# A change to a kernel

A Trainium2 kernel in raw Bass. Each change is traced through the code before it is run; then its result is given, and at the end why.

## The inputs

From the reference program:

~~~python
kernel_name = 'mk_gps_d1_gnn_r8_762b44'
~~~

The reference program's inputs, by name, type and shape:

~~~text
x: float32 [6250, 256]
src: int32 [100000]
dst: int32 [100000]
L0_gnn_fc1_w: float32 [256, 256]
L0_gnn_attn_l1: float32 [8, 32]
L0_gnn_attn_r1: float32 [8, 32]
L0_gnn_bias1: float32 [256]
L0_gnn_fc2_w: float32 [256, 256]
L0_gnn_attn_l2: float32 [1, 256]
L0_gnn_attn_r2: float32 [1, 256]
L0_gnn_bias2: float32 [256]
L0_gnn_wb0: float32 [256, 256]
L0_gnn_bb0: float32 [256]
L0_gnn_wb1: float32 [256, 512]
L0_gnn_bb1: float32 [256]
L0_mix_w_qkv: float32 [256, 768]
L0_mix_b_qkv: float32 [768]
L0_mix_norm_g: float32 [256]
L0_mix_norm_b: float32 [256]
L0_mix_w_fc1: float32 [256, 768]
L0_mix_b_fc1: float32 [768]
L0_mix_w_fc2: float32 [768, 256]
L0_mix_b_fc2: float32 [256]
L0_ffn_gate_w: float32 [256, 8]
L0_ffn_gate_b: float32 [8]
L0_ffn_w1: float32 [8, 256, 1024]
L0_ffn_b1: float32 [8, 1024]
L0_ffn_w2: float32 [8, 1024, 256]
L0_ffn_b2: float32 [8, 256]
~~~

## The kernel

This version passes the check below. Parts that the changes do not touch are left out, as marked.

~~~python
from contextlib import ExitStack
import concourse.bass as bass
from concourse import mybir
# ... lines 4 to 9 stand in the diff
P = 128
N, D = 6250, 256
NODES_T = 125
NT = N // NODES_T
E = 100000
ET = -(-E // P)
ROWS = 112
RT = 7
ET_PAD = ROWS * RT
# ... lines 19 to 25 stand in the diff
H1, D1 = 8, 32
BIG = 1e30
PAD_DST = 1000000
EPS = 1e-5
HIDDEN = 3 * D
# ... lines 31 to 34 left out
assert NODES_T * NT == N and ET + NT - 1 <= BATCHES * GROUP and ET < ET_PAD and CAP <= SLOTS and BATCHES % UNROLL == 0
class Memory:
    pass
class Chain:
    def __init__(self, eng, sem, turn=0, per_turn=0, base=0):
        self.eng, self.sem, self.turn, self.per_turn, self.base, self.n = eng, sem, turn, per_turn, base, 0
    def done(self, ins):
        ins.then_inc(self.sem, 1)
        self.n += 1
        return self.n
    def wait(self, n=None):
        n = self.n if n is None else n
        self.eng.wait_ge(self.sem, self.turn * self.per_turn + (self.base + n))
# ... lines 48 to 57 left out
def build_steps(nc, m):
    with ExitStack() as scope:
        ei = sb(nc, scope, "ei", [ROWS, RT, ROW_E], I32)
# ... lines 61 to 70 left out
        edge_i = sb(nc, scope, "edge_i", [P, RT], I32)
        node_t = sb(nc, scope, "node_t", [P, RT])
        node_i = sb(nc, scope, "node_i", [P, RT], I32)
# ... lines 74 to 91 left out
        stored = m.sem("step_tables_stored")
        turned = m.sem("steps_turned")
        copied = m.sem("steps_copied")
        own = m.sem("steps_dve")
# ... lines 96 to 98 left out
        with nc.Block() as block:
            @block.gpsimd
            def _(pool):
# ... lines 102 to 106 left out
                pool.affine_select(out=m.ident[:, :], in_=m.ident[:, :], compare_op=ALU.not_equal, fill=1.0,
# ... lines 108 to 126 left out
            def _(sp):
# ... lines 128 to 140 left out
                rest = E - (E // P) * P
                row = E // P - (RT - 1) * ROWS
                sp.dma_start(ei[0:1, 0, P + 1:ROW_E], m.dst[0:WIN - 1].rearrange("(a b) -> a b", a=1)).then_inc(loaded, 16)
                sp.dma_start(ei[row:row + 1, RT - 1, 0:rest], m.src[E - rest:E].rearrange("(a b) -> a b", a=1)
                             ).then_inc(loaded, 16)
                sp.dma_start(ei[row:row + 1, RT - 1, P:P + 1 + rest],
                             m.dst[E - rest - 1:E].rearrange("(a b) -> a b", a=1)).then_inc(loaded, 16)
                n_loads += 3
                sp.wait_ge(own, 1)
# ... lines 150 to 153 left out
                sp.dma_start(fin_b[:, :], m.last_step.rearrange("(a b) -> a b", a=1).to_broadcast([P, ET_PAD])
                             ).then_inc(fin_moved, 16)
                sp.wait_ge(tiles_known, 1)
                sp.dma_start(m.step_node.rearrange("(c p) -> p c", p=P), node_i[:, :]).then_inc(stored, 16)
                sp.wait_ge(flags_made, 1)
                whole = STEPS // P
                part = STEPS - whole * P
                for k, t in ((None, dl), (0, flag), (1, flag)):
                    there = m.step_dl if k is None else m.step_flags[k]
                    here = t if k is None else t[:, k]
                    sp.dma_start(there[0:whole * P].rearrange("(c p) e -> p c e", p=P),
                                 here[:, 0:whole, :]).then_inc(stored, 16)
                    sp.dma_start(there[whole * P:STEPS], here[0:part, whole, :]).then_inc(stored, 16)
                sp.dma_start(m.step_cont.rearrange("(c p) -> p c", p=P), cont[:, :]).then_inc(stored, 16)
# ... lines 168 to 174 stand in the diff
                me = Chain(dve, own)
                dve.wait_ge(loaded, 16 * n_loads)
                me.done(dve.tensor_copy(ef[:, :, :], ei[:, :, :]))
                me.wait()
                dve.wait_ge(consts, 8)
                me.done(dve.tensor_scalar(last[:, :], ef[:, :, ROW_E - 2], float(N - 1), None, ALU.min))
                me.wait()
                for t in range(RT):
                    me.done(dve.tensor_scalar(junk[0:ROWS, 0:NT - 1], bounds[0:ROWS, :], last[:, t:t + 1], None,
                                              ALU.is_le, ALU.add, accum_out=crossed[:, t:t + 1]))
                    me.wait()
                dve.tensor_tensor(fin[:, :], crossed[:, :], tile_no[:, :], ALU.add).then_inc(fin_ready, 1)
                dve.wait_ge(fin_moved, 32)
                for c in range(RT):
                    me.done(dve.tensor_scalar(junk[:, :], fin_b[:, :], step_no[:, c:c + 1], None,
                                              ALU.is_lt, ALU.add, accum_out=edge_t[:, c:c + 1]))
                    me.wait()
                me.done(dve.tensor_tensor(node_t[:, :], step_no[:, :], edge_t[:, :], ALU.subtract))
# ... lines 193 to 196 left out
                me.done(dve.tensor_scalar(base[:, :], node_t[:, :], float(NODES_T), None, ALU.mult))
# ... lines 198 to 201 left out
                for c in range(RT):
                    me.done(dve.tensor_scalar(dl[:, c, :], rows[:, c, P + 1:ROW_E - 1], base[:, c:c + 1], None,
                                              ALU.subtract))
# ... lines 205 to 209 left out
                me.done(dve.scalar_tensor_tensor(valid[:, :, :], dl[:, :, :], float(NODES_T - 1), ge[:, :, :],
                                                 ALU.is_le, ALU.mult))
                me.wait()
                for k in range(2):
                    me.done(dve.scalar_tensor_tensor(flag[:, k], edge[:, k], -BIG, valid[:, :, :],
                                                     ALU.mult, ALU.mult))
                me.done(dve.tensor_scalar(flag[:, 2], valid[:, :, :], 2 * BIG, -BIG, ALU.mult, ALU.add))
                me.done(dve.tensor_scalar(ge[:, :, 0], edge[:, 0, :, 0], -1.0, 1.0, ALU.mult, ALU.add))
                me.wait()
                me.done(dve.tensor_tensor(ge[:, :, 0], ge[:, :, 0], valid[:, :, 0], ALU.mult))
                me.wait()
                me.done(dve.scalar_tensor_tensor(cont[:, :], dl[:, :, 0], 1.0, ge[:, :, 0], ALU.add, ALU.mult))
                me.wait()
                dve.tensor_scalar(cont[:, :], cont[:, :], -1.0, None, ALU.add).then_inc(flags_made, 1)
                for q in range(3 * RT):
                    c = q // 3
                    w = min(P, STEPS - c * P)
# ... lines 227 to 230 left out
            def _(pe):
# ... lines 232 to 234 left out
                for q in range(3 * RT):
                    c = q // 3
                    w = min(P, STEPS - c * P)
# ... lines 238 to 241 left out
def fold_weights(nc, m):
    with ExitStack() as scope:
# ... lines 244 to 247 left out
        head_of = sb(nc, scope, "head_of", [P, 2, H1])
        mask = sb(nc, scope, "mask", [P, 2, H1])
        spread = sb(nc, scope, "spread", [P, 2, 2 * H1 + 2])
# ... lines 251 to 256 left out
        own = m.sem("weights_dve")
        folded = m.sem("weights_folded")
# ... lines 259 to 270 left out
        with nc.Block() as block:
            @block.sync
            def _(sp):
                nonlocal loads
                def load(to, frm):
                    nonlocal loads
                    sp.dma_start(to, frm).then_inc(loaded, 16)
                    loads += 1
                for k, name in enumerate(["L0_gnn_fc1_w", "L0_gnn_wb0", "L0_gnn_fc2_w"]):
                    load(raw[:, :, k * D:k * D + D], m.io[name].rearrange("(r p) c -> p r c", p=P))
                load(raw[:, :, 3 * D:5 * D], m.io["L0_gnn_wb1"].rearrange("(r p) c -> p r c", p=P))
                load(wqkv[:, :, :], m.io["L0_mix_w_qkv"].rearrange("(r p) c -> p r c", p=P))
                for k, name in enumerate(["L0_gnn_attn_l1", "L0_gnn_attn_r1", "L0_gnn_attn_l2", "L0_gnn_attn_r2"]):
                    load(att[:, :, k], m.io[name].rearrange("h d -> (h d)").rearrange("(r p) -> p r", p=P))
# ... lines 285 to 300 left out
            def _(pe):
# ... lines 302 to 306 left out
                pe.wait_ge(folded, 1)
# ... lines 308 to 312 left out
                ins.then_inc(folded, 1)
            @block.vector
            def _(dve):
# ... lines 316 to 329 left out
                dve.sem_inc(folded, 1)
# ... lines 331 to 333 left out
                dve.wait_ge(folded, 2)
# ... lines 335 to 339 left out
def project_nodes(nc, m):
    with ExitStack() as scope:
# ... lines 342 to 349 left out
        pT = [ps(nc, scope, f"pT{k}") for k in range(2)]
# ... lines 351 to 364 left out
        own = m.sem("proj_dve")
        base_ready = m.sem("proj_base")
        with nc.Block() as block:
# ... lines 368 to 388 left out
            def _(pool):
                pool.memset(xn[:, :, D:D + 1], 1.0).then_inc(base_ready, 1)
                for u in range(2):
                    pool.memset(stage[:, u, 0:H1 * (D1 + 1)], 1.0).then_inc(base_ready, 1)
# ... lines 393 to 396 left out
            def _(dve):
# ... lines 398 to 402 left out
                with nc.vector.Fori(0, NT // 2) as i:
                    me = Chain(dve, own, i, 8)
                    for u in range(2):
# ... lines 406 to 411 left out
                        dve.tensor_scalar(mv[:, 0, 1:2], mv[:, 1, 1:2], EPS, None, ALU.add).then_inc(var_ready, 1)
# ... lines 413 to 450 left out
            def _(act):
                with nc.scalar.Fori(0, NT // 2) as i:
                    for u in range(2):
                        t = i * 2 + u
                        act.wait_ge(xT_done, t + 1)
                        act.copy(xT[:, u].rearrange("p c n -> p (c n)"), pT[u][:, 0:2 * NODES_T]).then_inc(xT_ready, 1)
                        act.wait_ge(proj_done, t + 1)
                        act.copy(stage[:, u, 0:H1 * (D1 + 1)].rearrange("p (h c) -> p h c", h=H1)[:, :, 0:D1],
                                 pA[u][0:NODES_T, 0:D].rearrange("p (h c) -> p h c", h=H1)).then_inc(m.act_own, 1)
                        act.copy(stage[:, u, H1 * (D1 + 1):], pA[u][0:NODES_T, D:D + H1]).then_inc(m.act_own, 1)
                        act.copy(m.er1[:, bass.ds(t, 1), :], pA[u][0:NODES_T, D + H1:D + 2 * H1].rearrange("p (a h) -> p a h", a=1)).then_inc(m.act_own, 1)
                        act.copy(skip[:, u].rearrange("p k d -> p (k d)"), pZ[u][0:NODES_T, :]).then_inc(m.act_own, 1)
# ... lines 463 to 470 left out
def mixer_attention(nc, m):
    with ExitStack() as scope:
# ... lines 473 to 485 left out
        own = m.sem("mix_dve")
# ... lines 487 to 492 left out
        with nc.Block() as block:
# ... lines 494 to 503 left out
            def _(pe):
# ... lines 505 to 507 left out
                pe.wait_ge(own, 1)
# ... lines 509 to 514 left out
                pe.wait_ge(own, 2)
                pe.matmul(pb[3][0:1, 0:D], nrow[:, :], bv, start=False, stop=True).then_inc(pe_done, 1)
                pe.wait_ge(own, 5)
# ... lines 518 to 590 left out
def mixer(nc, m):
    W = 2 * NODES_T
    with ExitStack() as scope:
# ... lines 594 to 621 left out
        own = m.sem("mixer_dve")
# ... lines 623 to 629 left out
        with nc.Block() as block:
            @block.sync
            def _(sp):
                def turn(p, u, i):
                    at = bass.ds(p * W, W)
                    sp.wait_ge(used, p + 1)
                    sp.dma_start(xn[:, u], m.xn_d[at, :].rearrange("(k p) d -> p k d", p=NODES_T)).then_inc(inn[u], 16)
                    sp.dma_start(xT[:, u], m.xT_d[bass.ds(p * 2 * P, 2 * P), :].rearrange("(k p) d -> p k d", p=P)
                                 ).then_inc(inn[u], 16)
                both(nc.sync, turn)
            @block.gpsimd
            def _(pool):
                def turn(p, u, i):
                    pool.wait_ge(var_ready, p + 1)
                    pool.tensor_tensor(rstd[:, :], var[:, :], m.half[0:NODES_T, :].to_broadcast([NODES_T, 2]), ALU.pow).then_inc(rstd_ready, 1)
                both(nc.gpsimd, turn)
            @block.vector
            def _(dve):
# ... lines 648 to 650 left out
                def turn(p, u, i):
                    me = Chain(dve, own, p, 10)
                    dve.wait_ge(xf_done, p + 1)
                    me.done(dve.tensor_tensor(r[:, u].rearrange("p k d -> p (k d)"), xn[:, u].rearrange("p k d -> p (k d)"),
                                              pX[0:NODES_T, :], ALU.add))
# ... lines 656 to 663 left out
                    me.done(dve.tensor_scalar(var[:, :], mv[:, :, 1], EPS, None, ALU.add))
# ... lines 665 to 667 left out
                    for k in range(2):
                        me.done(dve.tensor_scalar(hn[:, k, :], r[:, u, k, :], mv[:, k, 0:1], rstd[:, k:k + 1],
                                                  ALU.subtract, ALU.mult))
# ... lines 671 to 674 left out
                    me.done(dve.tensor_tensor(o[:, u].rearrange("p k d -> p (k d)"), r[:, u].rearrange("p k d -> p (k d)"),
                                              pY[0:NODES_T, :], ALU.add))
# ... lines 677 to 680 left out
                both(nc.vector, turn)
            @block.tensor
            def _(pe):
                def turn(p, u, i):
                    pe.wait_ge(inn[u], 32 * i + 32)
                    for k in range(2):
                        at = pX[0:NODES_T, k * D:k * D + D]
                        for c in range(2):
                            pe.matmul(at, xT[:, u, k, c * NODES_T:(c + 1) * NODES_T], m.wx[:, c, :], start=(c == 0), stop=False)
                        ins = pe.matmul(at, m.ones[0:1, 0:NODES_T], m.brow[:, 3, :], start=False, stop=True)
                    ins.then_inc(xf_done, 1)
                    pe.wait_ge(hn_ready, p + 1)
                    for c in range(2):
                        for k in range(2):
                            ins = pe.transpose(pH[:, c * W + k * NODES_T:c * W + (k + 1) * NODES_T],
                                               hn[:, k, c * P:c * P + P], m.ident[0:NODES_T, 0:NODES_T])
                    ins.then_inc(hT_done, 1)
                    pe.wait_ge(hT_ready, p + 1)
                    for q in range(6):
                        if q >= 4:
                            pe.wait_ge(gelu_done, p * 6 + (q - 3))
                        for c in range(2):
                            ins = pe.matmul(pF[q % 4][:, 0:W], m.wf1[:, c, q * P:q * P + P], hT[:, c, :],
                                            start=(c == 0), stop=(c == 1))
                        ins.then_inc(fc1_done, 1)
                    pe.wait_ge(gelu_done, p * 6 + 6)
                    for k in range(2):
                        at = pY[0:NODES_T, k * D:k * D + D]
                        for q in range(6):
                            pe.matmul(at, gT[:, q, k * NODES_T:(k + 1) * NODES_T], m.wf2[:, q, :], start=(q == 0), stop=False)
                        ins = pe.matmul(at, m.ones[0:1, 0:NODES_T], m.brow[:, 2, :], start=False, stop=True)
                    ins.then_inc(fc2_done, 1)
                both(nc.tensor, turn)
            @block.scalar
            def _(act):
                def turn(p, u, i):
                    act.wait_ge(hT_done, p + 1)
                    act.copy(hT[:, :, :].rearrange("p c n -> p (c n)"), pH[:, 0:2 * W]).then_inc(hT_ready, 1)
                    for q in range(6):
                        act.wait_ge(fc1_done, p * 6 + (q + 1))
                        act.activation(gT[:, q, :], pF[q % 4][:, 0:W], ACT.Gelu, bias=m.b1col[:, q:q + 1]
                                       ).then_inc(gelu_done, 1)
                    act.wait_ge(out_ready, p + 1)
                    act.dma_start(m.mix_d[bass.ds(p * W, W), :].rearrange("(k p) d -> p k d", p=NODES_T), o[:, u]
                                  ).then_inc(sent[u], 16)
                both(nc.scalar, turn)
                act.wait_ge(sent[0], 16 * (pairs - pairs // 2) + 16)
                act.wait_ge(sent[1], 16 * (pairs // 2) + 16)
def convolve(nc, m, name, heads, width, table, er, acc, degree):
    H, C = heads, width + 1
    W = H * C + (1 if degree else 0)
    ROW = H * C + H
    folded = H == 1
    with ExitStack() as scope:
        def t(n, shape, dt=F32):
            return sb(nc, scope, f"{name}_{n}", shape, dt)
        idx = t("idx", [P, UNROLL, GROUP], I32)
# ... lines 738 to 746 stand in the diff
        bw = t("bw", [H, GE])
        carry = t("carry", [H, 1])
        fall = t("fall", [H, 1])
        ln_scale = t("ln_scale", [H, NODES_T])
        scale = t("scale", [NODES_T, H])
        ex = t("ex", [P, GROUP, H])
        wr = t("wr", [P, GROUP, W]) if not folded else None
        pE = ps(nc, scope, f"{name}_pE")
        pT = ps(nc, scope, f"{name}_pT", (P, GE))
# ... lines 756 to 758 left out
        loaded = [s(f"flags_in{u}") for u in range(2)]
        gathered = [s(f"rows_in{u}") for u in range(UNROLL)]
        idx_ready, rows_used, scans_done = s("idx_ready"), s("rows_used"), s("scans_done")
        hotT_ready, er_ready, er_done = s("hotT_ready"), s("er_ready"), s("er_done")
# ... lines 763 to 781 stand in the diff
                    for k in range(2):
# ... lines 783 to 790 stand in the diff
                    pool.wait_ge(rows_used, n + 1)
                    pool.sem_inc(m.hold, 1)
                    pool.tensor_copy(idx[:, u, :], m.idx_all[:, bass.ds(n * GROUP, GROUP)]).then_inc(idx_ready, 1)
                    pool.wait_ge(idx_ready, n + 1)
# ... lines 795 to 798 left out
                            in_offset=bass.IndirectOffsetOnAxis(ap=idx[:, u, k:k + 1].bitcast(U32), axis=0),
                        ).then_inc(gathered[u], 16)
                gather(0, 0)
                turns(nc.gpsimd, lambda b, u, i: gather(b + 1, (u + 1) % UNROLL))
# ... lines 803 to 828 stand in the diff
                def one_hot_edges(me, n, par):
                    if not folded:
                        me.done(dve.tensor_tensor(hot[:, par],
                                                  m.dl_all[:, bass.ds(n * GROUP, GROUP)].rearrange("p (k a) -> p k a", a=1)
                                                  .to_broadcast([P, GROUP, NODES_T]),
                                                  m.iota[:, :].rearrange("p (a n) -> p a n", a=1)
                                                  .to_broadcast([P, GROUP, NODES_T]), ALU.is_equal))
                def edge_logits(me, n, q, fill):
                    dve.wait_ge(er_done, n + 1)
# ... lines 838 to 868 stand in the diff
                            ins = dve.tensor_scalar(hot[:, 0, k, :], m.iota[:, :], m.dl_all[:, bass.ds(b * GROUP + k, 1)],
                                                    ex[:, k, :], ALU.is_equal, ALU.mult)
                            ins.then_inc(wr_ready, 1)
                    else:
                        dve.tensor_tensor(wr[:, :, 0:H * C].rearrange("p k (h c) -> p k h c", h=H),
                                          rows[:, u, :, 0:H * C].rearrange("p k (h c) -> p k h c", h=H),
# ... lines 875 to 928 stand in the diff
                turns(nc.vector, turn)
            @block.tensor
            def _(pe):
                def spread_er(n, par):
# ... lines 933 to 940 stand in the diff
                    for k in range(GROUP):
# ... lines 942 to 948 stand in the diff
                    ins.then_inc(c_back, 1)
                    pe.wait_ge(sel_ready, n + 1)
                    pe.matmul(pE[0:NODES_T, 256:256 + H], ln_scale[:, :], m.ident[0:H, 0:H], start=True, stop=True
                              ).then_inc(sel_done, 1)
                def sum_step(b, u, k):
                    if folded:
                        pe.wait_ge(wr_ready, b * GROUP + (k + 1))
                    elif k == 0:
                        pe.wait_ge(wr_ready, b + 1)
                    pe.wait_ge(add_done, b * GROUP + (k + 1))
                    pe.matmul(pA[k % 4][0:NODES_T, 0:W], hot[:, 0 if folded else u % 2, k, :],
                              rows[:, u, k, 0:C] if folded else wr[:, k, :], start=True, stop=True).then_inc(agg_done, 1)
                spread_er(0, 0)
                turn_logits(0)
                turn_max(0)
# ... lines 964 to 973 stand in the diff
def finish_first(nc, m):
    with ExitStack() as scope:
        z0 = sb(nc, scope, "z0", [NODES_T, 2, D])
        z1 = sb(nc, scope, "z1", [NODES_T, 2, D])
        inv = sb(nc, scope, "inv", [NODES_T, NT, H1])
# ... lines 979 to 982 left out
        pT = [ps(nc, scope, f"qT{k}") for k in range(2)]
# ... lines 984 to 989 left out
        own, ones_in = m.sem("finish_first_dve"), m.sem("second_ones")
        with nc.Block() as block:
# ... lines 992 to 1013 left out
            def _(dve):
                start = Chain(dve, own)
# ... lines 1016 to 1018 left out
                acc = m.acc[:, :, :]
                start.done(dve.tensor_scalar(inv[:, :, :], acc[:, :, 0:H1 * C1].rearrange("p t (h c) -> p t h c", h=H1)[:, :, :, D1],
                                             1e-30, None, ALU.max))
                start.done(dve.tensor_scalar(m.norm[:, :], acc[:, :, H1 * C1], 1.0, None, ALU.max))
# ... lines 1023 to 1026 left out
                with nc.vector.Fori(0, NT // 2) as i:
                    me = Chain(dve, own, i, 10, start.n)
                    for u in range(2):
                        t = i * 2 + u
                        dve.wait_ge(inn[u], 32 * i + 32)
                        me.done(dve.tensor_tensor(
                            h[:, u, :].rearrange("p (h c) -> p h c", h=H1),
                            m.acc[:, bass.ds(t, 1), 0:H1 * C1].rearrange("p a (h c) -> p (a h) c", h=H1)[:, :, 0:D1],
                            inv[:, bass.ds(t, 1), :].rearrange("p a h -> p h a").to_broadcast([NODES_T, H1, D1]), ALU.mult))
                        me.done(dve.scalar_tensor_tensor(z0[:, u, :], z0[:, u, :], m.norm[:, bass.ds(t, 1)],
                                                         m.bias_b[0:NODES_T, 0, :], ALU.mult, ALU.add))
                        me.wait()
                        me.done(dve.tensor_tensor(h[:, u, :], h[:, u, :], z0[:, u, :], ALU.add))
# ... lines 1040 to 1045 left out
                        me.done(dve.tensor_tensor(z1n[:, u, :], z1[:, u, :], pZ[u][0:NODES_T, 0:D], ALU.add))
# ... lines 1047 to 1051 left out
            def _(pe):
                with nc.tensor.Fori(0, NT // 2) as i:
                    for u in range(2):
                        t = i * 2 + u
                        pe.wait_ge(h_ready, t + 1)
                        for c in range(2):
                            ins = pe.transpose(pT[u][:, c * NODES_T:(c + 1) * NODES_T], h[:, u, c * P:c * P + P],
# ... lines 1059 to 1067 left out
            def _(act):
                act.wait_ge(ones_in, 1)
                with nc.scalar.Fori(0, NT // 2) as i:
                    for u in range(2):
                        t = i * 2 + u
                        act.wait_ge(hT_done, t + 1)
                        act.copy(hT[:, :, :].rearrange("p c n -> p (c n)"), pT[u][:, 0:2 * NODES_T]).then_inc(hT_ready, 1)
                        act.wait_ge(proj_done, t + 1)
                        act.wait_ge(sent[u], 32 * i + 32)
                        act.copy(stage[:, u, 0:D], pA[u][0:NODES_T, 0:D]).then_inc(m.act_own2, 1)
                        act.copy(stage[:, u, C2:C2 + 1], pA[u][0:NODES_T, D:D + 1]).then_inc(m.act_own2, 1)
                        act.copy(m.er2[:, bass.ds(t, 1), :], pA[u][0:NODES_T, D + 1:D + 2].rearrange("p (a h) -> p a h", a=1)).then_inc(m.act_own2, 1)
                        act.wait_ge(m.act_own2, t * 3 + 3)
                        act.sem_inc(m.second_copied2, 1)
def route(nc, m):
    with ExitStack() as scope:
# ... lines 1084 to 1098 left out
        before = sb(nc, scope, "before", [NODES_T, NT, EXPERTS])
# ... lines 1100 to 1107 left out
        pT = ps(nc, scope, "rT")
# ... lines 1109 to 1113 left out
        xT_done, xT_ready, gate_done, own = s("route_xT_done"), s("route_xT_ready"), s("gate_done"), s("route_dve")
# ... lines 1115 to 1118 left out
        with nc.Block() as block:
# ... lines 1120 to 1213 left out
            def _(act):
                with nc.scalar.Fori(0, NT) as t:
                    act.wait_ge(xT_done, t + 1)
                    act.copy(xT[:, :, :].rearrange("p c n -> p (c n)"), pT[:, 0:2 * NODES_T]).then_inc(xT_ready, 1)
        wide = [NODES_T, NT, EXPERTS]
        rep = lambda a: a.rearrange("p (t a) -> p t a", a=1).to_broadcast(wide)
        with nc.Block() as block:
# ... lines 1221 to 1282 left out
            def _(act):
                act.wait_ge(hot_ready, 1)
                act.activation(logit[:, :, :], logit[:, :, :], ACT.Exp).then_inc(exp_done, 1)
# ... lines 1286 to 1309 left out
def experts(nc, m):
# ... lines 1311 to 1313 left out
    with ExitStack() as scope:
# ... lines 1315 to 1322 left out
        pT = [ps(nc, scope, f"eT{k}") for k in range(2)]
# ... lines 1324 to 1333 left out
        def turns(eng, body):
            with eng.Fori(0, EXPERTS // 2) as i:
                for v in range(2):
                    for u in range(2):
                        body(i * 4 + (v * 2 + u), v, u, i, i * 2 + v)
        with nc.Block() as block:
            @block.sync
            def _(sp):
                def turn(n, v, u, i, e):
                    if u == 0:
                        sp.wait_ge(w_used, e + 1)
                        sp.dma_start(w1[:, v], m.w1_flat[bass.ds(e * D, D), :].rearrange("(r p) f -> p r f", p=P)).then_inc(w_in[v], 16)
                        sp.dma_start(w2[:, v], m.w2_flat[bass.ds(e * FF, FF), :].rearrange("(q p) d -> p q d", p=P)).then_inc(w_in[v], 16)
                        sp.dma_start(b1[:, v], m.io["L0_ffn_b1"][bass.ds(e, 1), :].rearrange("a (q p) -> p (a q)", p=P)).then_inc(w_in[v], 16)
                        sp.dma_start(b2[:, v, :], m.io["L0_ffn_b2"][bass.ds(e, 1), :]).then_inc(w_in[v], 16)
                    sp.wait_ge(x_used, n + 1)
                    sp.dma_start(xr[:, u], m.xbuf[bass.ds(n * W, W), :].rearrange("(k p) d -> p k d", p=NODES_T)).then_inc(x_in[u], 16)
                turns(nc.sync, turn)
            @block.tensor
            def _(pe):
                def turn(n, v, u, i, e):
                    pe.wait_ge(x_in[u], 32 * i + (16 * v + 16))
                    for c in range(2):
                        for k in range(HT):
                            ins = pe.transpose(pT[c][:, k * NODES_T:(k + 1) * NODES_T], xr[:, u, k, c * P:c * P + P],
                                               m.ident[0:NODES_T, 0:NODES_T])
                    ins.then_inc(xT_done, 1)
                    pe.wait_ge(w_in[v], 64 * i + 64)
                    pe.wait_ge(xT_ready, n + 1)
                    for q in range(FQ):
                        if q >= 4:
                            pe.wait_ge(h_ready if q % 2 == 0 else h_act, n * (FQ // 2) + (q - 4) // 2 + 1)
                        for c in range(2):
                            ins = pe.matmul(pF[q % 4][:, 0:W], w1[:, v, c, q * P:q * P + P], xT[:, c, :],
                                            start=(c == 0), stop=(c == 1))
                        ins.then_inc(fc1_done, 1)
                    pe.wait_ge(h_ready, n * (FQ // 2) + FQ // 2)
                    pe.wait_ge(h_act, n * (FQ // 2) + FQ // 2)
                    for k in range(HT):
                        pe.wait_ge(y_ready, n * HT + (k + 1))
                        at = pY[k % 2][0:NODES_T, 0:D]
                        for q in range(FQ):
                            pe.matmul(at, hT[:, q, k * NODES_T:(k + 1) * NODES_T], w2[:, v, q, :], start=(q == 0), stop=False)
                        ins = pe.matmul(at, m.ones[0:1, 0:NODES_T], b2[:, v, :], start=False, stop=True)
                        ins.then_inc(fc2_done, 1)
                turns(nc.tensor, turn)
            @block.scalar
            def _(act):
                def turn(n, v, u, i, e):
                    act.wait_ge(xT_done, n + 1)
                    act.copy(xT[:, 0, :], pT[0][:, 0:W]).then_inc(m.xTe_own, 1)
                    act.copy(xT[:, 1, :], pT[1][:, 0:W]).then_inc(m.xTe_own, 1)
                    act.wait_ge(m.xTe_own, n * 2 + 2)
                    act.sem_inc(xT_ready, 1)
                    for q in range(1, FQ, 2):
                        act.wait_ge(fc1_done, n * FQ + (q + 1))
                        act.activation(hT[:, q, :], pF[q % 4][:, 0:W], ACT.Relu, bias=b1[:, v, q:q + 1]).then_inc(h_act, 1)
                    act.wait_ge(y_ready, n * HT + (HT + 2))
                    act.dma_start(m.ybuf[bass.ds(n * W, W), :].rearrange("(k p) d -> p k d", p=NODES_T), y[:, u]).then_inc(sent[u], 16)
# ... lines 1393 to 1396 left out
            def _(dve):
                for given, k in ((w_used, 2), (x_used, 2), (y_ready, 2), (sent[0], 16), (sent[1], 16)):
                    dve.sem_inc(given, k)
                def turn(n, v, u, i, e):
                    for q in range(0, FQ, 2):
                        dve.wait_ge(fc1_done, n * FQ + (q + 1))
                        dve.tensor_scalar(hT[:, q, :], pF[q % 4][:, 0:W], b1[:, v, q:q + 1], 0.0, ALU.add, ALU.max).then_inc(h_ready, 1)
                    dve.sem_inc(x_used, 1)
                    dve.wait_ge(sent[u], 32 * i + (16 * v + 16))
                    for k in range(HT):
                        dve.wait_ge(fc2_done, n * HT + (k + 1))
                        dve.tensor_copy(y[:, u, k, :], pY[k % 2][0:NODES_T, 0:D]).then_inc(y_ready, 1)
                    if u == 1:
                        dve.sem_inc(w_used, 1)
                turns(nc.vector, turn)
def combine(nc, m, out):
    K = 10
    with ExitStack() as scope:
        at = sb(nc, scope, "read10", [NODES_T, K], I32)
# ... lines 1416 to 1421 left out
        moved, y_in, x_in, done, own, sent = s("read_moved"), s("y_in"), s("x2_in"), s("combined"), s("combine_dve"), s("out_sent")
        lims = s("limits")
        with nc.Block() as block:
# ... lines 1425 to 1450 left out
            def _(dve):
# ... lines 1452 to 1454 left out
                with nc.vector.Fori(0, NT // K) as i:
                    me = Chain(dve, own, i, 9 + K)
                    dve.wait_ge(y_in, 16 * K * i + 16 * K)
                    for k in range(K):
                        me.done(dve.tensor_scalar(yr[:, k, :], yr[:, k, :], m.prob[:, bass.ds(i * K + k, 1)], None, ALU.mult))
# ... lines 1460 to 1471 left out
                    me.done(dve.tensor_tensor(x2[:, :, :], x2[:, :, :], r[:, :, :], ALU.add))
# ... lines 1473 to 1478 left out
ROW1, ROW2 = H1 * C1 + H1, C2 + 1
def gps_layer(nc, io, out):
    with ExitStack() as ctx:
# ... lines 1482 to 1500 left out
        m.step_dl = dram("step_dl", [STEPS, P])
        m.step_flags = dram("step_flags", [2, STEPS, P])
        m.step_node = dram("step_node", [RT * P], I32)
# ... lines 1504 to 1509 left out
        m.xbuf = dram("xbuf", [XROWS, D])
        m.ybuf = dram("ybuf", [EXPERTS * SLOTS, D])
        t = lambda name, shape, dt=F32: sb(nc, ctx, name, shape, dt)
        m.ident, m.ones, m.lane, m.iota = t("ident", [P, P]), t("ones", [P, P]), t("lane", [P, 1]), t("iota", [P, NODES_T])
# ... lines 1514 to 1520 stand in the diff
        m.er1, m.er2 = t("er1", [NODES_T, NT, H1]), t("er2", [NODES_T, NT, 1])
        m.brow, m.bias_b = t("brow", [1, 6, D]), t("bias_b", [P, 2, D])
        m.gate_w, m.gate_bb = t("gate_w", [P, 2, EXPERTS]), t("gate_bb", [P, EXPERTS])
        m.prob, m.read_at, m.slot10 = t("prob", [NODES_T, NT]), t("read_at", [NODES_T, NT], I32), t("slot10", [NODES_T, 10], I32)
# ... lines 1525 to 1545 left out
        with ExitStack() as conv:
            m.acc = sb(nc, conv, "acc", [NODES_T, NT, H1 * C1 + 1])
            phase(convolve, "conv1", H1, D1, m.tab1, m.er1, m.acc, True)
            phase(finish_first)
            phase(convolve, "conv2", 1, D, m.tab2, m.er2, m.acc, False)
# ... lines 1551 to 1573 left out
~~~

## The check

Each version is built for the chip and then run in the instruction-level simulator with its race detector on. The run must end, and the outputs must be finite and agree with the reference within bounds. A version can fail by a data race, a semaphore race, a deadlock, NaN or inf, wrong values, a read of memory that it has not written, or a refusal by the build. The simulator fills memory that was never written with NaN and refuses most reads of bytes that still belong to an earlier tile.

## Change 1, to the kernel above

~~~diff
--- before.py
+++ after.py
@@ -4,6 +4,7 @@
 F32 = mybir.dt.float32
 I32 = mybir.dt.int32
 U32 = mybir.dt.uint32
+BF16 = mybir.dt.bfloat16
 ALU = mybir.AluOpType
 ACT = mybir.ActivationFunctionType
 AX = mybir.AxisListType.X
@@ -19,7 +20,7 @@
 GROUP = 8
 BATCHES = 104
 UNROLL = 4
-STEPS = (BATCHES + 1) * GROUP
+STEPS = (BATCHES + 2) * GROUP
 GE = GROUP * P
 WIN = P + 2
 ROW_E = P + WIN
@@ -168,7 +169,7 @@
                 sp.wait_ge(stored, 16 * 8)
                 sp.dma_start(m.node_tab[:, :], m.step_node[0:STEPS].rearrange("(a b) -> a b", a=1)).then_inc(stored, 16)
                 sp.dma_start(m.cont_dl[:, :], bass.AP(tensor=m.step_cont.tensor, offset=0,
-                                                      ap=[[0, H1], [GROUP, BATCHES + 1]])).then_inc(stored, 16)
+                                                      ap=[[0, H1], [GROUP, BATCHES + 2]])).then_inc(stored, 16)
                 sp.wait_ge(stored, 16 * 10)
             @block.vector
             def _(dve):
@@ -738,9 +739,11 @@
         rows = t("rows", [P, UNROLL, GROUP, ROW])
         dl_b = t("dl_b", [NODES_T, 2, GE])
         flags = t("flags", [H, 2, 2, GE])
-        hotT = t("hotT", [NODES_T, GE])
+        hotT = t("hotT", [NODES_T, GE], BF16)
         hot = t("hot", [P, 2, GROUP, NODES_T])
-        er_s = t("er_s", [NODES_T, 2, GROUP, H])
+        parts = t("parts", [NODES_T, NT, 3, H], BF16)
+        rest = t("rest", [NODES_T, 2, NT, H])
+        er_s = t("er_s", [NODES_T, 2, GROUP, 3, H], BF16)
         z = t("z", [P, GROUP, H])
         lz = t("lz", [P, GROUP, H])
         fw = t("fw", [H, GE])
@@ -763,19 +766,18 @@
         lz_ready, lzT_done, c_back = s("lz_ready"), s("lzT_done"), s("c_back")
         sel_ready, sel_done, scale_ready = s("sel_ready"), s("sel_done"), s("scale_ready")
         t_ready, ex_ready, wr_ready = s("t_ready"), s("ex_ready"), s("wr_ready")
-        agg_done, add_done, own, er_used = s("agg_done"), s("add_done"), s("own"), s("er_used")
+        agg_done, add_done, own, parts_ready = s("agg_done"), s("add_done"), s("own"), s("parts_ready")
         def turns(eng, body):
             with eng.Fori(0, BATCHES // UNROLL) as i:
                 for u in range(UNROLL):
                     body(i * UNROLL + u, u, i)
-        def after(u, i, ring):
-            n = u + 1
+        def after(u, i, ring, ahead=1):
+            n = u + ahead
             return n % ring, i * (UNROLL // ring) + n // ring
         with nc.Block() as block:
             @block.sync
             def _(sp):
                 def load(n, u):
-                    sp.wait_ge(scans_done, n + 1)
                     sp.dma_start(dl_b[:, u, :],
                                  m.step_dl[bass.ds(n * GROUP, GROUP), :].rearrange("(a s) e -> a (s e)", a=1)
                                  .to_broadcast([NODES_T, GE])).then_inc(loaded[u], 16)
@@ -783,8 +785,12 @@
                         sp.dma_start(flags[:, u, k, :],
                                      m.step_flags[k, bass.ds(n * GROUP, GROUP), :].rearrange("(a s) e -> a (s e)", a=1)
                                      .to_broadcast([H, GE])).then_inc(loaded[u], 16)
+                def turn(b, u, i):
+                    sp.wait_ge(scans_done, b + 1)
+                    load(b + 2, u % 2)
                 load(0, 0)
-                turns(nc.sync, lambda b, u, i: load(b + 1, (u + 1) % 2))
+                load(1, 1)
+                turns(nc.sync, turn)
             @block.gpsimd
             def _(pool):
                 def gather(n, u):
@@ -803,26 +809,31 @@
             @block.scalar
             def _(act):
                 regs = [act.alloc_register(f"{name}_act{k}") for k in range(UNROLL * GROUP)]
-                def begin(n, par, lot):
-                    act.wait_ge(er_used, n + 1)
+                def take_er(par, lot):
                     for k in range(GROUP):
                         j = act.snap(lot[k], min_val=0, max_val=NT - 1)
-                        act.copy(er_s[:, par, k:k + 1, :], er[:, bass.ds(j, 1), :]).then_inc(er_ready, 1)
+                        act.copy(er_s[:, par, k:k + 1].rearrange("p a c h -> p a (c h)"),
+                                 parts[:, bass.ds(j, 1)].rearrange("p a c h -> p a (c h)")).then_inc(er_ready, 1)
+                def exps(n):
+                    act.wait_ge(sel_done, n + 1)
+                    act.activation(scale[:, :], pE[0:NODES_T, 256:256 + H], ACT.Exp).then_inc(scale_ready, 1)
                     act.wait_ge(t_ready, n + 1)
                     act.activation(ex[:, :, :], z[:, :, :], ACT.Exp).then_inc(ex_ready, 1)
-                    act.wait_ge(sel_done, n + 1)
-                    act.activation(scale[:, :], pE[0:NODES_T, 256:256 + H], ACT.Exp).then_inc(scale_ready, 1)
                 def turn(b, u, i):
                     if u == 0:
-                        act.load(regs, m.node_tab[0:1, bass.ds(i * (UNROLL * GROUP) + GROUP, UNROLL * GROUP)])
-                    begin(b + 1, (u + 1) % 2, regs[u * GROUP:(u + 1) * GROUP])
-                act.load(regs[0:GROUP], m.node_tab[0:1, 0:GROUP])
-                begin(0, 0, regs[0:GROUP])
+                        act.load(regs, m.node_tab[0:1, bass.ds(i * (UNROLL * GROUP) + 2 * GROUP, UNROLL * GROUP)])
+                    exps(b + 1)
+                    take_er(u % 2, regs[u * GROUP:(u + 1) * GROUP])
+                act.wait_ge(parts_ready, 1)
+                act.load(regs[0:2 * GROUP], m.node_tab[0:1, 0:2 * GROUP])
+                take_er(0, regs[0:GROUP])
+                exps(0)
+                take_er(1, regs[GROUP:2 * GROUP])
                 turns(nc.scalar, turn)
             @block.vector
             def _(dve):
                 regs = [dve.alloc_register(f"{name}_dve{k}") for k in range(UNROLL * GROUP)]
-                def one_hot_nodes(me, n, par, fill):
+                def one_hot_nodes(n, par, fill):
                     dve.wait_ge(loaded[par], fill * 48 + 48)
                     dve.tensor_scalar(hotT[:, :], dl_b[:, par, :], m.lane[0:NODES_T, :], None, ALU.is_equal
                                       ).then_inc(hotT_ready, 1)
@@ -838,31 +849,41 @@
                     dve.wait_ge(gathered[q], fill * (16 * GROUP) + 16 * GROUP)
                     me.done(dve.tensor_tensor(z[:, :, :], rows[:, q, :, H * C:ROW],
                                               pE[:, 0:GROUP * H].rearrange("p (k h) -> p k h", k=GROUP), ALU.add))
+                    yield
                     me.wait()
-                    dve.sem_inc(er_used, 1)
                     me.done(dve.scalar_tensor_tensor(lz[:, :, :], z[:, :, :], 0.2, z[:, :, :], ALU.mult, ALU.max))
+                    yield
                     me.wait()
                     dve.tensor_tensor(lz[:, :, :], lz[:, :, :],
                                       m.in_all[:, bass.ds(n * GROUP, GROUP)].rearrange("p (k a) -> p k a", a=1)
                                       .to_broadcast([P, GROUP, H]), ALU.min).then_inc(lz_ready, 1)
-                def running_max(me, n, par):
+                def forward_max(me, n, par):
                     dve.wait_ge(lzT_done, n + 1)
-                    me.done(dve.tensor_tensor_scan(fw[:, :], flags[:, par, 0, :], pT[0:H, :], carry[:, 0:1], ALU.add, ALU.max))
-                    me.wait()
+                    me.forward = me.done(dve.tensor_tensor_scan(fw[:, :], flags[:, par, 0, :], pT[0:H, :], carry[:, 0:1],
+                                                                ALU.add, ALU.max))
+                def backward_max(me, n, par):
+                    me.wait(me.forward)
                     dve.tensor_tensor_scan(bw[:, ::-1], flags[:, par, 1, ::-1], fw[:, ::-1], -BIG, ALU.add, ALU.max
                                            ).then_inc(scans_done, 1)
-                    dve.wait_ge(scans_done, n + 3)
-                    me.done(dve.tensor_tensor(fall[:, :], carry[:, :], bw[:, 0:1], ALU.subtract))
-                    me.wait()
-                    me.done(dve.tensor_copy(carry[:, :], fw[:, GE - 1:GE]))
+                def carry_over(me, n):
+                    dve.wait_ge(scans_done, n + 1)
+                    me.fell = me.done(dve.tensor_tensor(fall[:, :], carry[:, :], bw[:, 0:1], ALU.subtract))
+                def carry_scale(me, n):
+                    me.wait(me.fell)
                     dve.tensor_scalar(ln_scale[:, :], m.iota[0:H, :], m.cont_dl[0:H, bass.ds(n, 1)], fall[:, 0:1],
                                       ALU.is_equal, ALU.mult).then_inc(sel_ready, 1)
-                def shifted(me, n):
+                    me.done(dve.tensor_copy(carry[:, :], fw[:, GE - 1:GE]))
+                def running_max(me, n, par):
+                    forward_max(me, n, par)
+                    backward_max(me, n, par)
+                    carry_over(me, n)
+                    carry_scale(me, n)
+                def shifted(n):
                     dve.wait_ge(c_back, n + 1)
                     dve.tensor_tensor(z[:, :, :], lz[:, :, :],
                                       pB[:, 0:GROUP * H].rearrange("p (k h) -> p k h", k=GROUP), ALU.subtract
                                       ).then_inc(t_ready, 1)
-                def weighted(me, b, u):
+                def weighted(b, u):
                     dve.wait_ge(ex_ready, b + 1)
                     if folded:
                         for k in range(GROUP):
@@ -875,54 +896,73 @@
                                           ex[:, :, :].rearrange("p k (h a) -> p k h a", a=1)
                                           .to_broadcast([P, GROUP, H, C]), ALU.mult).then_inc(wr_ready, 1)
                 start = Chain(dve, own)
-                for given, n in ((scans_done, 2), (rows_used, UNROLL), (er_used, 2), (add_done, 4)):
+                for given, n in ((rows_used, UNROLL), (add_done, 4)):
                     dve.sem_inc(given, n)
                 start.done(dve.memset(acc[:, :, :], 0.0))
                 start.done(dve.memset(carry[:, :], -BIG))
                 if degree:
                     start.done(dve.memset(wr[:, :, W - 1:W], 1.0))
-                start.wait()
-                one_hot_nodes(start, 0, 0, 0)
+                left = er[:, :, :]
+                for k in range(3):
+                    start.done(dve.tensor_copy(parts[:, :, k, :], left))
+                    start.wait()
+                    if k < 2:
+                        start.done(dve.tensor_tensor(rest[:, k], left, parts[:, :, k, :], ALU.subtract))
+                        start.wait()
+                        left = rest[:, k]
+                dve.sem_inc(parts_ready, 1)
+                one_hot_nodes(0, 0, 0)
                 one_hot_edges(start, 0, 0)
-                edge_logits(start, 0, 0, 0)
+                for _ in edge_logits(start, 0, 0, 0):
+                    pass
                 running_max(start, 0, 0)
-                shifted(start, 0)
+                one_hot_nodes(1, 1, 0)
+                shifted(0)
                 start.wait()
                 def turn(b, u, i):
                     me = Chain(dve, own, b, 6 if folded else 7, start.n)
                     if u == 0:
                         dve.load(regs, m.node_tab[0:1, bass.ds(i * (UNROLL * GROUP), UNROLL * GROUP)])
                     nodes = [dve.snap(r, min_val=0, max_val=NT - 1) for r in regs[u * GROUP:(u + 1) * GROUP]]
-                    par, fill = after(u, i, 2)
+                    par, _fill = after(u, i, 2)
                     q, qfill = after(u, i, UNROLL)
-                    one_hot_nodes(me, b + 1, par, fill)
-                    weighted(me, b, u)
-                    one_hot_edges(me, b + 1, par)
-                    edge_logits(me, b + 1, q, qfill)
-                    if not folded:
-                        dve.wait_ge(wr_ready, b + 1)
-                        dve.sem_inc(rows_used, 1)
-                    def scale_over():
-                        part = acc[:, bass.ds(nodes[0], 1), 0:H * C].rearrange("p a (h c) -> p (a h) c", h=H)
-                        dve.wait_ge(scale_ready, b + 1)
-                        me.done(dve.tensor_tensor(part, part, scale[:, :].rearrange("p (h a) -> p h a", a=1)
-                                                  .to_broadcast([NODES_T, H, C]), ALU.mult))
                     def add(k):
                         part = acc[:, bass.ds(nodes[k], 1), 0:W]
                         if k == 0:
-                            me.wait()
+                            me.wait(scaled)
                         else:
                             dve.wait_ge(add_done, b * GROUP + (k + 4))
                         dve.wait_ge(agg_done, b * GROUP + (k + 1))
                         dve.tensor_tensor(part, part, pA[k % 4][0:NODES_T, 0:W].rearrange("p (a c) -> p a c", a=1),
                                           ALU.add).then_inc(add_done, 1)
-                    scale_over()
-                    for k in range(4):
-                        add(k)
-                    running_max(me, b + 1, par)
-                    for k in range(4, GROUP):
-                        add(k)
-                    shifted(me, b + 1)
+                    weighted(b, u)
+                    one_hot_edges(me, b + 1, par)
+                    logits = edge_logits(me, b + 1, q, qfill)
+                    next(logits)
+                    part = acc[:, bass.ds(nodes[0], 1), 0:H * C].rearrange("p a (h c) -> p (a h) c", h=H)
+                    dve.wait_ge(scale_ready, b + 1)
+                    scaled = me.done(dve.tensor_tensor(part, part, scale[:, :].rearrange("p (h a) -> p h a", a=1)
+                                                       .to_broadcast([NODES_T, H, C]), ALU.mult))
+                    next(logits)
+                    add(0)
+                    for _ in logits:
+                        pass
+                    if not folded:
+                        dve.wait_ge(wr_ready, b + 1)
+                        dve.sem_inc(rows_used, 1)
+                    add(1)
+                    add(2)
+                    forward_max(me, b + 1, par)
+                    add(3)
+                    backward_max(me, b + 1, par)
+                    add(4)
+                    carry_over(me, b + 1)
+                    add(5)
+                    carry_scale(me, b + 1)
+                    add(6)
+                    one_hot_nodes(b + 2, *after(u, i, 2, 2))
+                    shifted(b + 1)
+                    add(7)
                     if folded:
                         dve.sem_inc(rows_used, 1)
                     me.close()
@@ -933,8 +973,9 @@
                     pe.wait_ge(hotT_ready, n + 1)
                     pe.wait_ge(er_ready, n * GROUP + GROUP)
                     for k in range(GROUP):
-                        ins = pe.matmul(pE[:, k * H:(k + 1) * H], hotT[:, k * P:(k + 1) * P], er_s[:, par, k, :],
-                                        start=True, stop=True)
+                        for c in range(3):
+                            ins = pe.matmul(pE[:, k * H:(k + 1) * H], hotT[:, k * P:(k + 1) * P], er_s[:, par, k, c, :],
+                                            start=(c == 0), stop=(c == 2))
                     ins.then_inc(er_done, 1)
                 def turn_logits(n):
                     pe.wait_ge(lz_ready, n + 1)
@@ -942,7 +983,7 @@
                         ins = pe.transpose(pT[0:H, k * P:(k + 1) * P], lz[:, k, :], m.ident[:, :])
                     ins.then_inc(lzT_done, 1)
                 def turn_max(n):
-                    pe.wait_ge(scans_done, n + 3)
+                    pe.wait_ge(scans_done, n + 1)
                     pe.sem_inc(m.hold, 1)
                     for k in range(GROUP):
                         ins = pe.transpose(pB[:, k * H:(k + 1) * H], bw[:, k * P:(k + 1) * P], m.ident[0:H, 0:H])
@@ -964,10 +1005,9 @@
                 def turn(b, u, i):
                     pe.wait_ge(scale_ready, b + 1)
                     spread_er(b + 1, (u + 1) % 2)
-                    for k in range(2):
-                        sum_step(b, u, k)
+                    sum_step(b, u, 0)
                     turn_logits(b + 1)
-                    for k in range(2, GROUP):
+                    for k in range(1, GROUP):
                         sum_step(b, u, k)
                     turn_max(b + 1)
                 turns(nc.tensor, turn)
@@ -1514,7 +1554,7 @@
         m.zeros, m.half, m.zrow = t("zeros", [P, D + 1]), t("half", [P, 1]), t("zrow", [NODES_T, D])
         m.idx_all, m.dl_all = t("idx_all", [P, STEPS], I32), t("dl_all", [P, STEPS])
         m.in_all = t("in_all", [P, STEPS])
-        m.node_tab, m.cont_dl = t("node_tab", [1, STEPS], I32), t("cont_dl", [H1, BATCHES + 1])
+        m.node_tab, m.cont_dl = t("node_tab", [1, STEPS], I32), t("cont_dl", [H1, BATCHES + 2])
         m.norm = t("norm", [NODES_T, NT])
         m.w1e, m.wb0T, m.wb1T = t("w1e", [P, 2, D + 16]), t("wb0T", [P, 2, D]), t("wb1T", [P, 4, D])
         m.w2e, m.wqT, m.wkv = t("w2e", [P, 2, D + 2]), t("wqT", [P, 2, D]), t("wkv", [P, 2, 2 * D])
~~~

### Trace

1. The hunks in order.
- BF16 is added as a name.
- STEPS goes 840 to 848, widening idx_all, dl_all, in_all, node_tab and the DRAM tables step_dl and step_flags.
- The cont_dl load reads 106 entries.
- hotT becomes bf16; `parts` and `rest` are new; er_s is bf16 with a split dimension of 3.
- er_used is replaced by parts_ready; `after` gains `ahead`.
- SP prefetches two batches and scans_done loses its head start of 2.
- ACT takes er two batches ahead and computes scale before ex.
- DVE: edge_logits is a generator, running_max is in four pieces, and the turn is reordered so that `shifted(b + 1)` precedes `add(7)`.
- PE: three accumulating matmuls per k in pE, scans_done waits of n+1, and turn_logits after one sum step.
- cont_dl gets 106 columns.

2. Table bounds. STEPS is 848, so whole = 6 and part = 80, and chunk 6 gives w = 80. step_node has 896 entries. The cont AP ends at 8·105 = 840, inside a 7·128 table of the kind `cont[:, :]` fills. ACT's last load at i = 25 covers 816 to 847, which ends exactly at 848. For b = 4i its first entry is (b+2)·8 = 32i+16, as written. The last SP load has n = 105, rows 840 to 847. All fit.

3. Space. For conv1 (H = 8) hotT drops 2048 bytes, er_s grows 512 to 768, parts adds 2400 and rest adds 3200. With about 132 bytes of tables the growth is near 3.9 KiB. Allocation lines are left out, so the total cannot be formed. conv2 shrinks.

4. Operands. hotT and er_s are both bf16 in SBUF and pE is fp32 PSUM. The largest matmul output slice is 8 columns. The three matmuls of one k run start, middle, stop before the next k starts. A start in the same bank clears bits, not data (the Trainium skill, PSUM), and groups are never interleaved. The sel matmul at column 256 comes after a whole spread_er. Three bf16 parts of an fp32 value keep about 24 bits, and the one-hot factor is exact. Values hold.

5. First writes. parts slice k is copied, `start.wait()` follows, then rest[k] is written and waited, then parts_ready is incremented. ACT waits parts_ready 1 before take_er. The er1 writer is ACT in an earlier Block; its closing lines are left out. The er2 writer waits act_own2 each turn. These waits also cover the acc, carry and wr memsets.

6. SP prefetch. Does load(b+2) overwrite a live buffer? It waits scans_done b+1. The backward scan of b is behind `me.wait(me.forward)` and behind er_done, which needs hotT_ready of b. So dl_b and both flags halves of b are finished, and that slot's earlier 48 increments were waited. For b = 103, u = 3, i = 25, `after(3,25,2,2)` gives slot 1, fill 52, and n = 105 is fill 52 of slot 1. Correct.

7. hotT and er_s. one_hot_nodes(b+2) follows edge_logits(b+1), which waited er_done b+2, so PE has finished with hotT. take_er for b+2 follows sel_done b+2, after spread_er(b+1) on PE, so slot b%2 is free. er_ready for PE is 8n+8, and n = 1 needs 16: take_er(0) and take_er(1). Closed.

8. Chain count. Edges 1 (not folded), z and lz 2, scaled 1, forward 1, fall 1, carry copy 1: 7, or 6 folded, matching per_turn. `me.wait()` before lz waits for scaled too. carry is overwritten only after `me.wait(me.fell)`.

9. Can the turn lock? PE's sum_step 7 needs add_done 8b+8, which is 4+8b+4, met by add(3). shifted needs c_back after sum 7 and the scans; adds 0 to 6 are already issued and carry_scale feeds sel_ready. turn_logits needs lz_ready, and DVE needs only agg_done 8b+1 before it, met by sum_step 0. ACT's exps(b+1) needs sel_done and t_ready, both supplied in turn b. No cycle.

10. WAR on ex, z, scale, ln_scale. ex(b+1) is written after t_ready b+2. Before shifted, DVE waited wr_ready (wide case), or c_back, which PE signals after waiting wr_ready 8b+8 (folded). z is rewritten after ex_ready. scale(b+1) is written after sel_done, which follows `me.wait(scaled)`. ln_scale(b+1) follows scale_ready b+1. In bank pE, ACT's read of column 256 is waited through scale_ready before the next spread_er, and the z add ends before lz_ready. Closed.

11. acc between turns: what orders add(7) of turn b-1 before the scale of turn b? Both read and write `acc[:, bass.ds(nodes..., 1), ...]`, and about 830 steps over 50 node tiles usually put both on the same tile. Inside a turn each add waits for its predecessor: `dve.wait_ge(add_done, b * GROUP + (k + 4))`. add(7) of b-1 brings add_done to 8b+4. The first DVE wait on `add_done` that requires it is add(1) of turn b, at 8b+5; the scale comes earlier.

12. Is there an indirect path? The waits before the scale in turn b are:
- ex_ready b+1: from ACT after t_ready b+1, incremented by shifted(b), now issued before add(7).
- er_done b+2: from hotT_ready of one_hot_nodes(b+1), also before add(7), and from er_ready after exps(b).
- gathered: from rows_used of older turns.
- scale_ready b+1: from sel_done, after carry_scale, before add(6).

None follows add(7). `me.close()` has its body left out. If it waits on the chain, the last own increment is the carry copy, issued before add(6), so it cannot stand for add(7).

13. The old order compared. There, shifted(b) was the last op of turn b-1, behind add(7); its t_ready passed through ACT to ex_ready. Also `me.wait()` after the z add of turn b came before the scale. Both paths crossed add(7) on an in-order engine. Now the z add is issued but `yield` returns before its `me.wait()`, so neither remains.

14. Does queue order suffice? The Trainium skill (VectorE) says the DRAIN does not make a same-engine read-after-write safe and that such a dependence needs a semaphore. It adds that one intervening DVE op removed the measured stale read. Here weighted, one_hot_edges (wide) and the z add intervene, so values would probably be right on silicon. That is an observation about staleness, whereas a race detector that works by semaphores sees a read and write of acc that nothing orders. The first such pair is add(7) of turn 0 and the scale of turn 1, in conv1.

15. Weighing. Bounds, chain counts, deadlock, PSUM banks and numerics close. The space total is open but the growth is small. The one open access is acc, on every schedule, with the doubt that the detector may accept same-engine distance. The forecast is a data race on acc between the last add of a turn and the next turn's rescale.

Verdict before the run: it fails with a data race (chance of passing: 37 in 100).

### Result

The version failed with a data race.

~~~text
RaceCondition: Single-core race (core 0)
READ(acc) without proper synchronization with prior op WRITE(acc) which is DVE instruction #665, but this READ is only synchronized with DVE instructions through #664.
Prior Instruction I-2400 : DVE TensorTensor out=[dt.float32@acc_set:R[DVE_tmp_2405][[13250, 125], [1, 265]]] in=[dt.float32@acc_set:R[DVE_tmp_2405][[13250, 125], [1, 265]], dt.float32@ps_conv1_pA3_set:[[512, 125], [1, 265]]] op=AluOpType.add  update:S[conv1_add_done]++1
Current Instruction I-2438 : DVE TensorTensor out=[dt.float32@acc_set:R[DVE_tmp_2443][[13250, 125], [1, 264]]] in=[dt.float32@acc_set:R[DVE_tmp_2443][[13250, 125], [1, 264]], dt.float32@conv1_scale_set:[[8, 125], [1, 8], [0, 33]]] op=AluOpType.mult  update:S[conv1_own]++1
~~~

## Trying a fix

Step 11 found this fault. I-2400, DVE #665, is add(7), which updates conv1_add_done; I-2438, which updates conv1_own, is the next turn's scale, synchronized only through #664. The scale needs add_done at b * GROUP + 4, which turn 0 gets from the initial 4.

~~~diff
--- before.py
+++ after.py
@@ -942,4 +942,5 @@
                     part = acc[:, bass.ds(nodes[0], 1), 0:H * C].rearrange("p a (h c) -> p (a h) c", h=H)
                     dve.wait_ge(scale_ready, b + 1)
+                    dve.wait_ge(add_done, b * GROUP + 4)
                     scaled = me.done(dve.tensor_tensor(part, part, scale[:, :].rearrange("p (h a) -> p h a", a=1)
                                                        .to_broadcast([NODES_T, H, C]), ALU.mult))
~~~

The new wait requires all eight adds of every earlier turn before acc is rescaled, and add(0) follows through me.wait(scaled). It cannot lock: add(7) of the earlier turn is already issued and needs only agg_done from sums whose inputs are ready. No count or space changes. The doubt left is a second race that the first hid, or the left-out body of me.close(); the printed reuse orders of hotT, er_s, z, carry and bw close. Chance of passing: 87 in 100.

The patched version passed the check.

The run confirms that one wait before the rescale clears the race and shows no second fault; the patched version was not run on a chip. For the check the patch is a cure. On a chip it probably changes no result, because other operations already stand between the two.

The forecast's "needs only agg_done" is false: that add also waits for `add_done`, which `add(6)` completes. The no-lock finding stands.

## Why change 1 failed

For the race detector, a read of `acc` on the engine that wrote it still needs a wait or an explicit drain that covers the write, though other operations intervene; the Trainium skill (VectorE) says that the DRAIN does not make a same-engine read-after-write safe. Such a wait may count the write itself or, as the old order did, a later operation of the same in-order engine. Before the change `shifted` stood behind the last add, and `me.wait()` stood between the z add and the rescale; the change moved both, and no wait that covers the last add was left. At least `weighted` and the z add intervene, so a chip is probably unharmed, not run.

On a chip. Only the checker objects to this; by the code and the pages no harm to the result on a chip follows (not run).

The trace in hindsight. The forecast was right, and for the right cause. Steps 11 to 13 decided it. Step 9 is false in "DVE needs only agg_done 8b+1 before it": before `lz_ready` DVE also waits for `ex_ready` b+1, `er_done` b+2, `gathered` and `scale_ready` b+1. Its no-deadlock finding stands, as those come from earlier turns or from `spread_er`, which PE issues first.

Step 12 left `me.close()` open, and step 15 doubted whether the detector rejects a pair of accesses separated only by distance on one engine. The result settles both against the failing version. Space in step 3 rested on left-out lines; both the failing and the patched version were built and run.

To carry over. When operations on one engine are reordered around a signalling op, or a chain wait is postponed, recheck each SBUF accumulator carried between turns: before the next turn's first read, find a wait that counts the last write or an operation ordered after it, or an explicit drain between the two.
